# A change to a kernel

A Trainium2 kernel in raw Bass. Each change is traced through the code before it is run; then its result is given, and at the end why.

## The kernel

This version passes the check below.

~~~python
from contextlib import ExitStack
import concourse.bass as bass
import numpy as np
from concourse import mybir
F32 = mybir.dt.float32
BF16 = mybir.dt.bfloat16
I32 = mybir.dt.int32
ALU = mybir.AluOpType
ACT = mybir.ActivationFunctionType
P = 128
SQ = 32
FG = 4
HOT = 5
HG = 3
PARTS = 3
RING = 2
ROW_UNITS = 8
HIDDEN = 512
def hots(t):
    return 3 if t == 0 else HOT
def schedule(t):
    order = "c0 c1 c2 c3 c4 c5 c6 h0 c7 d" if t == 0 else "c0 h0 c1 f c2 1 c3 h1 c4 2 c5 3 c6 d"
    return [(x[0], int(x[1:] or 0)) for x in order.split()]
def units(t, kind, n_fields):
    h = hots(t)
    if kind == "h":
        return [range(a, min(a + HG, h)) for a in range(0, h, HG)]
    return [range(a, min(a + FG, n_fields)) for a in range(h, n_fields, FG)]
def slot_order(table_rows):
    by_size = sorted(range(len(table_rows)), key=lambda f: (table_rows[f], f))
    hot = sorted(by_size[:HOT])
    return hot + [f for f in range(len(table_rows)) if f not in hot]
def pick_order(fields, n_dense):
    n = len(fields)
    half = n // 2
    def row(slot_a, slot_b):
        a, b = sorted((fields[slot_a], fields[slot_b]))
        return a * (n - 1) - a * (a - 1) // 2 + b - a - 1
    order = []
    for j in range(n - 1):
        for k in range(1, half + 1):
            order.append(row(j, j + k) if j + k < n else row(j + k - n, j + 1))
    order += [n * (n - 1) // 2 + d for d in range(n_dense)]
    rows = np.array(order).reshape(-1, P).T
    columns = np.arange(HIDDEN).reshape(P, -1).T.reshape(-1)
    return rows[:, :, None], columns[None, None, :]
def lay_out_ids(ids, fields):
    of_tile = ids[:, fields].reshape(-1, P, len(fields))
    gathered = of_tile.transpose(1, 0, 2).reshape(-1, P)
    looked_up = of_tile[:, :, :HOT].transpose(0, 2, 1).reshape(-1, P)
    return np.ascontiguousarray(np.concatenate([gathered, looked_up]), dtype=np.int32)
def first_rows(_, table_rows, fields):
    begin = np.concatenate([[0], np.cumsum(table_rows)])
    return np.tile(begin[fields], (P, 1)).astype(np.int32)
def dlrm_tower(nc, dense, ids, starts, table, table_rows, fields, w1, b1, w2, b2, w3, out):
    N = starts.shape[1]
    B = dense.shape[0]
    TILES = B // P
    D = table.shape[1]
    ND = dense.shape[1]
    H1, H2 = w1.shape[2], w2.shape[1]
    DC = D // P
    Q = P // SQ
    HALF = N // 2
    F1 = N * HALF
    FC = F1 // P
    C1 = H1 // P
    C2 = H2 // P
    V = table_rows[fields[0]]
    VC = -(-V // P)
    VP = V // VC
    VH = VC // 2
    LOADS = 2 * HOT
    assert N == SQ and DC == 2 and ND == HALF and H1 == HIDDEN and VP * VC == V and VC % 2 == 0
    assert all(table_rows[f] == V for f in fields[:HOT])
    uses = [(t, kind, k) for t in range(TILES) for kind, k in schedule(t) if kind in "ch"]
    use_no = {use: n for n, use in enumerate(uses)}
    cold = [(t, k) for t in range(TILES) for k in range(len(units(t, "c", N)))]
    cold_no = {unit: n for n, unit in enumerate(cold)}
    assert all(sorted(k for kind, k in schedule(t) if kind == x) == list(range(len(units(t, x, N))))
               for t in range(TILES) for x in "ch")
    def uses_before(t):
        return sum(1 for use in uses if use[0] < t)
    def landed_count(n):
        return 16 * sum(len(units(t, "c", N)[k]) for t, k in cold[n % ROW_UNITS:n + 1:ROW_UNITS])
    with ExitStack() as ctx:
        def sb(name, shape, dt=F32):
            return ctx.enter_context(nc.sbuf_tensor(name, shape, dt))
        def psum(name, shape):
            return ctx.enter_context(nc.psum_tensor(name, shape, F32))
        def sem(name):
            return ctx.enter_context(nc.semaphore(name))
        ids_all = sb("ids_all", [P, TILES, N], I32)
        starts_sb = sb("starts_sb", [P, N], I32)
        rows_all = sb("rows_all", [P, TILES, N], I32)
        rows = [sb(f"rows{r}", [P, FG, D]) for r in range(ROW_UNITS)]
        turned = sb("turned", [P, DC, P, N])
        squares = sb("squares", [P, N * N])
        picked = sb("picked", [P, F1])
        dense_sb = sb("dense_sb", [P, TILES, ND])
        feats = sb("feats", [P, FC, P])
        hid1 = sb("hid1", [P, C1, P])
        hid2 = sb("hid2", [P, C2, P])
        y_row = [sb(f"y_row{u}", [1, P]) for u in range(2)]
        w1_sb = sb("w1_sb", [P, FC, H1])
        w2_sb = sb("w2_sb", [P, C1, H2])
        b1_sb = sb("b1_sb", [P, C1])
        ends = sb("ends", [2 * C2, P])
        ends_sb = sb("ends_sb", [P, 2 * C2])
        b2_sb = ends_sb[:, 0:C2]
        w3_sb = ends_sb[:, C2:2 * C2]
        ident = sb("ident", [P, P])
        loaded = [sb(f"loaded{u}", [VP, VH, D]) for u in range(2)]
        parts = sb("parts", [VP, PARTS, HOT, VC, D], BF16)
        hot_ids = [sb(f"hot_ids{u}", [VP, HOT, P], I32) for u in range(2)]
        one_hot = sb("one_hot", [VP, VC, HOT, P], BF16)
        row_int = sb("row_int", [VP, VC], I32)
        row_no = sb("row_no", [VP, VC])
        ring_ps = [psum(f"ring_ps{k}", [P, DC, FG, P]) for k in range(RING)]
        dots_ps = psum("dots_ps", [P, SQ, N])
        feat_ps = psum("feat_ps", [P, FC, P])
        hid1_ps = feat_ps
        hid2_ps = psum("hid2_ps", [P, FC, P])
        y_ps = hid2_ps[0:1, C2, :]
        last_feat_ps = [ring_ps[0][:, b, :, :] for b in range(2)]
        last_hid1_ps = [ring_ps[1][:, b, 0, :] for b in range(2)]
        last_hid1_ps += [dots_ps[:, b * HALF:b * HALF + FG, :].rearrange("p g f -> p (g f)") for b in range(2)]
        last_hid2_ps = [bank[:, 0, :] for bank in last_feat_ps]
        ids_landed = [sem("first_ids_landed"), sem("ids_landed")]
        rows_known = sem("rows_known")
        weights_landed = sem("weights_landed")
        ends_landed = sem("ends_landed")
        ends_turned = sem("ends_turned")
        ends_moved = sem("ends_moved")
        dense_landed = sem("dense_landed")
        ident_zero = sem("ident_zero")
        ident_ready = sem("ident_ready")
        row_ints_made = sem("row_ints_made")
        row_nos_made = sem("row_nos_made")
        table_landed = [sem(f"table_landed{u}") for u in range(2)]
        parts_made_act = sem("parts_made_act")
        parts_made_dve = sem("parts_made_dve")
        hot_ids_landed = [sem(f"hot_ids_landed{u}") for u in range(2)]
        one_hot_made = sem("one_hot_made")
        rows_landed = [sem(f"rows_landed{r}") for r in range(ROW_UNITS)]
        ring_ready = sem("ring_ready")
        ring_moved = [sem("ring_moved_dve"), sem("ring_moved_act")]
        dots_ready = sem("dots_ready")
        squared = sem("squared")
        pairs_picked = [sem("pairs_picked_act"), sem("pairs_picked_dve")]
        dense_put = sem("dense_put")
        feat_ready = sem("feat_ready")
        feat_moved = sem("feat_moved")
        last_feat_moved = sem("last_feat_moved")
        hid1_ready = sem("hid1_ready")
        hid1_moved = sem("hid1_moved")
        hid2_ready = sem("hid2_ready")
        hid2_moved = sem("hid2_moved")
        y_ready = sem("y_ready")
        y_moved = sem("y_moved")
        y_stored = [sem(f"y_stored{u}") for u in range(2)]
        hot_parts = [(t, k) for t in range(TILES) for k in range(len(units(t, "h", N)))]
        def made_by(t, k):
            return hot_parts.index((t, k)) + 1
        def table_of(j):
            first = sum(table_rows[:fields[j // 2]])
            rows_of = table[first:first + V, :].rearrange("(p c) d -> p c d", c=VC)
            return rows_of[:, j % 2 * VH:(j % 2 + 1) * VH, :]
        def part(k, j):
            return parts[:, k, j // 2, j % 2 * VH:(j % 2 + 1) * VH, :]
        def split_after(t, kind, k):
            if kind != "c":
                return []
            n = cold_no[t, k]
            return [n] if n < LOADS else []
        def pick(copy, half):
            j, end = ((0, HALF - 1), (HALF - 1, N - 1))[half]
            flat = squares[:]
            pairs = bass.AP(flat.tensor, flat.offset + (N + 1) * j + 1, [list(flat.ap[0]), [N + 1, end - j], [1, HALF]])
            return copy(picked[:, j * HALF:end * HALF].rearrange("p (j k) -> p j k", k=HALF), pairs)
        block = ctx.enter_context(nc.Block())
        n_rows = P * TILES * N // P
        ids_cold = ids[0:n_rows, :].rearrange("(p a) b -> p (a b)", p=P).rearrange("p (t f) -> p t f", f=N)
        ids_hot = ids[n_rows:, :].rearrange("(t h) s -> t (h s)", h=HOT)
        @block.sync
        def _(sp):
            def load_hot_ids(t):
                sp.dma_start(hot_ids[t % 2][:].rearrange("p h s -> p (h s)"),
                             ids_hot[t:t + 1, :].to_broadcast([VP, HOT * P])).then_inc(hot_ids_landed[t % 2], 16)
            def load_table(j):
                if j > 1:
                    sp.wait_ge(parts_made_dve, 2 * (j - 1))
                sp.dma_start(loaded[j % 2][:], table_of(j)).then_inc(table_landed[j % 2], 16)
            sp.dma_start(ids_all[:, 0:1, :], ids_cold[:, 0:1, :]).then_inc(ids_landed[0], 16)
            sp.dma_start(starts_sb[:], starts).then_inc(ids_landed[0], 16)
            sp.dma_start(ids_all[:, 1:, :], ids_cold[:, 1:, :]).then_inc(ids_landed[1], 16)
            for j in range(2):
                load_table(j)
            for t in range(2):
                load_hot_ids(t)
            for j in range(2, 6):
                load_table(j)
            with nc.allow_non_contiguous_dma(reason="a bias column for each partition, a few hundred elements"):
                sp.dma_start(ends[0:C2, :], b2.rearrange("(c p) -> c p", p=P)).then_inc(ends_landed, 16)
                sp.dma_start(ends[C2:2 * C2, :], w3.rearrange("(c p) a -> c (p a)", p=P)).then_inc(ends_landed, 16)
                sp.dma_start(b1_sb[:], b1.rearrange("(p c) -> p c", c=C1)).then_inc(weights_landed, 16)
            sp.dma_start(w1_sb[:], w1).then_inc(weights_landed, 16)
            sp.dma_start(w2_sb[:], w2.rearrange("(p c) n -> p c n", c=C1)).then_inc(weights_landed, 16)
            sp.dma_start(dense_sb[:], dense.rearrange("(t p) d -> p t d", p=P)).then_inc(dense_landed, 16)
            for j in range(6, LOADS):
                load_table(j)
            for t in range(TILES):
                if t + 2 < TILES:
                    sp.wait_ge(one_hot_made, made_by(t, len(units(t, "h", N)) - 1))
                    load_hot_ids(t + 2)
                if t:
                    sp.wait_ge(y_moved, t)
                    sp.dma_start(out[(t - 1) * P:t * P, :].rearrange("b a -> a b"), y_row[(t - 1) % 2][:]).then_inc(y_stored[(t - 1) % 2], 16)
            sp.wait_ge(y_moved, TILES)
            sp.dma_start(out[(TILES - 1) * P:, :].rearrange("b a -> a b"), y_row[(TILES - 1) % 2][:]).then_inc(y_stored[(TILES - 1) % 2], 16)
            for u in range(2):
                sp.wait_ge(y_stored[u], 16 * (TILES // 2))
        @block.gpsimd
        def _(pool):
            pool.memset(ident[:], 0.0).then_inc(ident_zero, 1)
            pool.wait_ge(ident_zero, 1)
            pool.affine_select(out=ident[:], in_=ident[:], compare_op=ALU.not_equal, fill=1.0, base=0,
                               pattern=[[-1, P]], channel_multiplier=1).then_inc(ident_ready, 1)
            pool.iota(row_int[:], [[1, VC]], base=0, channel_multiplier=VC).then_inc(row_ints_made, 1)
            for n, (t, k) in enumerate(cold):
                if k == 0 and t < 2:
                    pool.wait_ge(rows_known, t + 1)
                if n >= ROW_UNITS:
                    before = cold[n - ROW_UNITS]
                    pool.wait_ge(ring_ready, DC * (use_no[before[0], "c", before[1]] + 1))
                for a, f in enumerate(units(t, "c", N)[k]):
                    pool.indirect_dma_start(
                        rows[n % ROW_UNITS][:, a, :], None, table,
                        bass.IndirectOffsetOnAxis(ap=rows_all[:, t, f:f + 1], axis=0),
                    ).then_inc(rows_landed[n % ROW_UNITS], 16)
        @block.tensor
        def _(pe):
            def ring_free(use, c):
                if use >= RING:
                    pe.wait_ge(ring_moved[c], use + 1 - RING)
            def turn(t, k):
                use, n = use_no[t, "c", k], cold_no[t, k]
                pe.wait_ge(rows_landed[n % ROW_UNITS], landed_count(n))
                for c in range(DC):
                    ring_free(use, c)
                    for a in range(len(units(t, "c", N)[k])):
                        last = pe.transpose(ring_ps[use % RING][:, c, a, :], rows[n % ROW_UNITS][:, a, c * P:(c + 1) * P], ident[:])
                    last.then_inc(ring_ready, 1)
            def look_up(t, k):
                use = use_no[t, "h", k]
                pe.wait_ge(one_hot_made, made_by(t, k))
                if t < 2:
                    pe.wait_ge(parts_made_dve, 4 * (units(t, "h", N)[k][-1] + 1))
                for c in range(DC):
                    ring_free(use, c)
                    for a, h in enumerate(units(t, "h", N)[k]):
                        for v in range(VC):
                            for x in range(PARTS):
                                last = pe.matmul(ring_ps[use % RING][:, c, a, :], parts[:, x, h, v, c * P:(c + 1) * P],
                                                 one_hot[:, v, h, :], start=(v == 0 and x == 0),
                                                 stop=(v == VC - 1 and x == PARTS - 1))
                    last.then_inc(ring_ready, 1)
            def dots(t):
                for moved in ring_moved:
                    pe.wait_ge(moved, uses_before(t + 1))
                if t:
                    pe.wait_ge(squared, 2 * t)
                for g in range(SQ):
                    for c in range(DC):
                        for q in range(Q):
                            x = turned[:, c, g * Q + q, :]
                            last = pe.matmul(dots_ps[q * SQ:(q + 1) * SQ, g, :], x, x, start=(c == 0), stop=(c == DC - 1))
                last.then_inc(dots_ready, 1)
            def feature(n):
                for half in pairs_picked:
                    pe.wait_ge(half, n + 1)
                pe.wait_ge(dense_put, n + 1)
                if n:
                    pe.wait_ge(hid1_moved, n * C1)
                for c in range(FC):
                    last = pe.transpose(feat_ps[:, c, :], picked[:, c * P:(c + 1) * P], ident[:])
                last.then_inc(feat_ready, 1)
            def layer1(n):
                if n == 0:
                    pe.wait_ge(weights_landed, 48)
                pe.wait_ge(feat_moved, n + 1)
                for m in range(C1):
                    for c in range(FC):
                        last = pe.matmul(hid1_ps[:, m, :], w1_sb[:, c, m * P:(m + 1) * P], feats[:, c, :],
                                         start=(c == 0), stop=(c == FC - 1))
                last.then_inc(hid1_ready, 1)
            def layer2(n):
                pe.wait_ge(hid1_moved, n * C1 + C1)
                if n:
                    pe.wait_ge(y_moved, n)
                for m in range(C2):
                    for c in range(C1):
                        last = pe.matmul(hid2_ps[:, m, :], w2_sb[:, c, m * P:(m + 1) * P], hid1[:, c, :],
                                         start=(c == 0), stop=(c == C1 - 1))
                last.then_inc(hid2_ready, 1)
            def layer3(n):
                pe.wait_ge(hid2_moved, n * C2 + C2)
                for c in range(C2):
                    last = pe.matmul(y_ps, w3_sb[:, c:c + 1], hid2[:, c, :], start=(c == 0), stop=(c == C2 - 1))
                last.then_inc(y_ready, 1)
            def last_tower(n):
                half = FC // 2
                pe.wait_ge(pairs_picked[0], n + 1)
                for c in range(FC):
                    if c == 1:
                        pe.wait_ge(pairs_picked[1], n + 1)
                        pe.wait_ge(dense_put, n + 1)
                    last = pe.transpose(last_feat_ps[c // half][:, c % half, :], picked[:, c * P:(c + 1) * P], ident[:])
                    if c % half == half - 1:
                        last.then_inc(feat_ready, 1)
                for h in range(2):
                    pe.wait_ge((feat_moved, last_feat_moved)[h], (n + 1, 1)[h])
                    for m in range(C1):
                        for c in range(h * half, (h + 1) * half):
                            last = pe.matmul(last_hid1_ps[m], w1_sb[:, c, m * P:(m + 1) * P], feats[:, c, :],
                                             start=(c == 0), stop=(c == FC - 1))
                        if h:
                            last.then_inc(hid1_ready, 1)
                for c in range(C1):
                    pe.wait_ge(hid1_moved, n * C1 + c + 1)
                    for m in range(C2):
                        last = pe.matmul(last_hid2_ps[m], w2_sb[:, c, m * P:(m + 1) * P], hid1[:, c, :],
                                         start=(c == 0), stop=(c == C1 - 1))
                        if c == C1 - 1:
                            last.then_inc(hid2_ready, 1)
                pe.wait_ge(y_moved, n)
                layer3(n)
            pe.wait_ge(ident_ready, 1)
            for t in range(TILES):
                for kind, k in schedule(t):
                    if kind == "c":
                        turn(t, k)
                    elif kind == "h":
                        look_up(t, k)
                    elif kind == "f":
                        feature(t - 1)
                    elif kind == "1":
                        layer1(t - 1)
                    elif kind == "2":
                        layer2(t - 1)
                    elif kind == "3":
                        layer3(t - 1)
                    else:
                        dots(t)
                if t == 0:
                    pe.wait_ge(ends_landed, 32)
                    pe.transpose(hid2_ps[:, 0, 0:2 * C2], ends[:], ident[0:2 * C2, 0:2 * C2]).then_inc(ends_turned, 1)
            last_tower(TILES - 1)
        def move_turned(eng, copy, c, t, kind, k):
            use, slots = use_no[t, kind, k], units(t, kind, N)[k]
            eng.wait_ge(ring_ready, DC * use + (1 + c))
            copy(turned[:, c, :, slots[0]:slots[-1] + 1],
                 ring_ps[use % RING][:, c, 0:len(slots), :].rearrange("p f s -> p s f")).then_inc(ring_moved[c], 1)
        @block.vector
        def _(dve):
            def make_one_hot(t, k):
                h = units(t, "h", N)[k]
                dve.wait_ge(hot_ids_landed[t % 2], 16 * (t // 2 + 1))
                for v in range(VC):
                    last = dve.tensor_scalar(one_hot[:, v, h[0]:h[-1] + 1, :], hot_ids[t % 2][:, h[0]:h[-1] + 1, :],
                                             row_no[:, v:v + 1], None, ALU.is_equal)
                last.then_inc(one_hot_made, 1)
            def split(j):
                dve.wait_ge(parts_made_act, 2 * j + 1)
                dve.tensor_tensor(loaded[j % 2][:], loaded[j % 2][:], part(0, j), ALU.subtract).then_inc(parts_made_dve, 1)
                dve.wait_ge(parts_made_act, 2 * j + 2)
                dve.tensor_tensor(part(2, j), loaded[j % 2][:], part(1, j), ALU.subtract).then_inc(parts_made_dve, 1)
            def square(t):
                dve.wait_ge(dots_ready, t + 1)
                if t:
                    dve.wait_ge(pairs_picked[0], t)
                    dve.wait_ge(pairs_picked[1], t)
                for rows_j in (slice(0, HALF), slice(HALF, N)):
                    dve.transpose(squares[:, rows_j.start * N:rows_j.stop * N].rearrange("p (j i) -> p j i", i=N),
                                  dots_ps[:, :, rows_j].rearrange("p s j -> p j s")).then_inc(squared, 1)
                if t:
                    dve.wait_ge(feat_ready, t)
                else:
                    dve.wait_ge(dense_landed, 16)
                dve.tensor_copy(picked[:, F1 - ND:], dense_sb[:, t, :]).then_inc(dense_put, 1)
                dve.wait_ge(squared, 2 * t + 2)
                pick(dve.tensor_copy, 1).then_inc(pairs_picked[1], 1)
            def move_y(n):
                dve.wait_ge(y_ready, n + 1)
                if n > 1:
                    dve.wait_ge(y_stored[n % 2], 16 * (n // 2))
                dve.tensor_copy(y_row[n % 2][:].rearrange("a (g q) -> a q g", q=Q),
                                y_ps.rearrange("a (q g) -> a q g", q=Q)).then_inc(y_moved, 1)
            def starts_of(n):
                return starts_sb[:].rearrange("p (a f) -> p a f", a=1).to_broadcast([P, n, N])
            dve.wait_ge(ids_landed[0], 32)
            dve.tensor_tensor(rows_all[:, 0:1, :], ids_all[:, 0:1, :], starts_of(1), ALU.add).then_inc(rows_known, 1)
            dve.wait_ge(ids_landed[1], 16)
            dve.tensor_tensor(rows_all[:, 1:, :], ids_all[:, 1:, :], starts_of(TILES - 1), ALU.add).then_inc(rows_known, 1)
            dve.wait_ge(row_ints_made, 1)
            dve.tensor_copy(row_no[:], row_int[:]).then_inc(row_nos_made, 1)
            dve.wait_ge(row_nos_made, 1)
            make_one_hot(0, 0)
            for t in range(TILES):
                if t == 1:
                    make_one_hot(1, 1)
                for kind, k in schedule(t):
                    if kind in "ch":
                        move_turned(dve, dve.tensor_copy, 0, t, kind, k)
                        for j in split_after(t, kind, k):
                            split(j)
                    if kind == "h" and t + 1 < TILES and not (t == 0 and k):
                        dve.wait_ge(ring_ready, DC * use_no[t, "h", k] + DC)
                        make_one_hot(t + 1, k)
                    if kind == "3":
                        move_y(t - 1)
                    if kind == "d":
                        square(t)
            n = TILES - 1
            dve.wait_ge(feat_ready, TILES + 1)
            dve.tensor_copy(feats[:, FC // 2:, :], last_feat_ps[1][:, 0:FC // 2, :]).then_inc(last_feat_moved, 1)
            dve.wait_ge(hid2_ready, TILES + 1)
            dve.tensor_scalar(hid2[:, 1, :], last_hid2_ps[1], b2_sb[:, 1:2], 0.0, ALU.add, ALU.max).then_inc(hid2_moved, 1)
            move_y(n)
        @block.scalar
        def _(act):
            def split(j):
                act.wait_ge(table_landed[j % 2], 16 * (j // 2 + 1))
                act.copy(part(0, j), loaded[j % 2][:]).then_inc(parts_made_act, 1)
                act.wait_ge(parts_made_dve, 2 * j + 1)
                act.copy(part(1, j), loaded[j % 2][:]).then_inc(parts_made_act, 1)
            def pick_first(t):
                act.wait_ge(squared, 2 * t + 2)
                if t:
                    act.wait_ge(feat_ready, t)
                pick(act.copy, 0).then_inc(pairs_picked[0], 1)
            def move_feature(n):
                act.wait_ge(feat_ready, n + 1)
                act.copy(feats[:], feat_ps[:]).then_inc(feat_moved, 1)
            def relu1(n):
                act.wait_ge(hid1_ready, n + 1)
                for m in range(C1):
                    act.activation(hid1[:, m, :], hid1_ps[:, m, :], ACT.Relu, bias=b1_sb[:, m:m + 1]).then_inc(hid1_moved, 1)
            def relu2(n):
                act.wait_ge(hid2_ready, n + 1)
                for m in range(C2):
                    act.activation(hid2[:, m, :], hid2_ps[:, m, :], ACT.Relu, bias=b2_sb[:, m:m + 1]).then_inc(hid2_moved, 1)
            for t in range(TILES):
                for kind, k in schedule(t):
                    if kind in "ch":
                        move_turned(act, act.copy, 1, t, kind, k)
                        for j in split_after(t, kind, k):
                            split(j)
                    elif kind == "f":
                        move_feature(t - 1)
                    elif kind == "1":
                        if t == 1:
                            act.wait_ge(weights_landed, 48)
                        relu1(t - 1)
                    elif kind == "2":
                        relu2(t - 1)
                    elif kind == "d":
                        pick_first(t)
                if t == 0:
                    act.wait_ge(ends_turned, 1)
                    act.copy(ends_sb[:], hid2_ps[:, 0, 0:2 * C2]).then_inc(ends_moved, 1)
                    act.wait_ge(ends_moved, 1)
            n = TILES - 1
            act.wait_ge(feat_ready, TILES)
            act.copy(feats[:, 0:FC // 2, :], last_feat_ps[0][:, 0:FC // 2, :]).then_inc(feat_moved, 1)
            for m in range(C1):
                act.wait_ge(hid1_ready, TILES + m)
                act.activation(hid1[:, m, :], last_hid1_ps[m], ACT.Relu, bias=b1_sb[:, m:m + 1]).then_inc(hid1_moved, 1)
            act.wait_ge(hid2_ready, TILES)
            act.activation(hid2[:, 0, :], last_hid2_ps[0], ACT.Relu, bias=b2_sb[:, 0:1]).then_inc(hid2_moved, 1)
def kernel(**inputs):
    import numpy as _np
    import concourse.bacc as _bacc
    from concourse import mybir as _mybir
    from concourse.bass_utils import run_bass_kernel_spmd as _run
    nc = _bacc.Bacc("TRN2", target_bir_lowering=False, num_devices=1)
    n_tables = sum(name.startswith("tbl_") for name in inputs)
    laid = {name: _np.ascontiguousarray(a) for name, a in inputs.items()}
    tables = [laid.pop(f"tbl_{f}") for f in range(n_tables)]
    table_rows = [a.shape[0] for a in tables]
    fields = slot_order(table_rows)
    laid["table"] = _np.concatenate(tables, axis=0)
    laid["ids"] = _np.ascontiguousarray(lay_out_ids(laid["ids"], fields))
    laid["starts"] = _np.ascontiguousarray(first_rows(laid["ids"].shape[1], table_rows, fields))
    n_samples, n_dense = laid["dense_ctx"].shape
    laid["dense_ctx"] = _np.ascontiguousarray(
        laid["dense_ctx"].reshape(n_samples // P, SQ, P // SQ, n_dense).transpose(0, 2, 1, 3).reshape(n_samples, n_dense))
    laid["W_top1"] = _np.ascontiguousarray(laid["W_top1"][pick_order(fields, n_dense)])
    arrays = {f"in_{name}": a for name, a in laid.items()}
    arg = {
        name: nc.dram_tensor(f"in_{name}", a.shape, _mybir.dt.from_np(a.dtype), kind="ExternalInput").ap()
        for name, a in laid.items()
    }
    out = nc.dram_tensor("out_0", (n_samples, 1), _mybir.dt.float32, kind="ExternalOutput").ap()
    dlrm_tower(nc, arg["dense_ctx"], arg["ids"], arg["starts"], arg["table"], table_rows, fields,
               arg["W_top1"], arg["b_top1"], arg["W_top2"], arg["b_top2"], arg["W_top3"], out)
    r = _run(nc, [arrays], core_ids=[0])
    return r.results[0]["out_0"]
~~~

## The check

Each version is built for the chip and then run in the instruction-level simulator with its race detector on. The run must end, and the outputs must be finite and agree with the reference within bounds. A version can fail by a data race, a semaphore race, a deadlock, NaN or inf, wrong values, a read of memory that it has not written, or a refusal by the build. The simulator fills memory that was never written with NaN and refuses most reads of bytes that still belong to an earlier tile.

## Change 1, to the kernel above

~~~diff
--- before.py
+++ after.py
@@ -12,20 +12,38 @@
 FG = 4
 HOT = 5
 HG = 3
+LOADED = 3
 PARTS = 3
 RING = 2
-ROW_UNITS = 8
+UNITS = 8
 HIDDEN = 512
 def hots(t):
     return 3 if t == 0 else HOT
-def schedule(t):
-    order = "c0 c1 c2 c3 c4 c5 c6 h0 c7 d" if t == 0 else "c0 h0 c1 f c2 1 c3 h1 c4 2 c5 3 c6 d"
+def schedule(t, n_tiles):
+    if t == 0:
+        order = "c0 c1 c2 c3 c4 c5 l0 l1 l2 c6 c7"
+    elif t == 1:
+        order = "d0 l0 d1 d2 l1 d3 d4 l2 d5 d6 l3 d7 l4 c0 c1 f c2 c3 c4 c5 c6 c7 1"
+    elif t < n_tiles:
+        order = "d0 l0 d1 d2 l1 d3 d4 2 l2 d5 d6 l3 3 d7 l4 c0 c1 f c2 c3 c4 c5 c6 c7 1"
+    else:
+        order = "d0 d1 d2 2 d3 d4 d5 3 d6 d7"
     return [(x[0], int(x[1:] or 0)) for x in order.split()]
 def units(t, kind, n_fields):
     h = hots(t)
     if kind == "h":
         return [range(a, min(a + HG, h)) for a in range(0, h, HG)]
-    return [range(a, min(a + FG, n_fields)) for a in range(h, n_fields, FG)]
+    n = n_fields - h
+    sizes = [n // UNITS + (k < n % UNITS) for k in range(UNITS)]
+    return [range(h + sum(sizes[:k]), h + sum(sizes[:k + 1])) for k in range(UNITS)]
+def ring_uses(t, n_tiles, n_fields):
+    for kind, k in schedule(t, n_tiles):
+        if kind == "c":
+            yield "c", k
+        if kind == "l":
+            for u, slots in enumerate(units(t, "h", n_fields)):
+                if k == slots[-1]:
+                    yield "h", u
 def slot_order(table_rows):
     by_size = sorted(range(len(table_rows)), key=lambda f: (table_rows[f], f))
     hot = sorted(by_size[:HOT])
@@ -71,18 +89,19 @@
     VP = V // VC
     VH = VC // 2
     LOADS = 2 * HOT
+    DG = SQ // 8
     assert N == SQ and DC == 2 and ND == HALF and H1 == HIDDEN and VP * VC == V and VC % 2 == 0
     assert all(table_rows[f] == V for f in fields[:HOT])
-    uses = [(t, kind, k) for t in range(TILES) for kind, k in schedule(t) if kind in "ch"]
+    uses = [(t, kind, k) for t in range(TILES) for kind, k in ring_uses(t, TILES, N)]
     use_no = {use: n for n, use in enumerate(uses)}
     cold = [(t, k) for t in range(TILES) for k in range(len(units(t, "c", N)))]
     cold_no = {unit: n for n, unit in enumerate(cold)}
-    assert all(sorted(k for kind, k in schedule(t) if kind == x) == list(range(len(units(t, x, N))))
-               for t in range(TILES) for x in "ch")
+    assert all(max(map(len, units(t, "c", N))) <= FG for t in range(TILES))
+    USES = UNITS + -(-HOT // HG)
     def uses_before(t):
         return sum(1 for use in uses if use[0] < t)
     def landed_count(n):
-        return 16 * sum(len(units(t, "c", N)[k]) for t, k in cold[n % ROW_UNITS:n + 1:ROW_UNITS])
+        return 16 * sum(len(units(t, "c", N)[k]) for t, k in cold[n % UNITS:n + 1:UNITS])
     with ExitStack() as ctx:
         def sb(name, shape, dt=F32):
             return ctx.enter_context(nc.sbuf_tensor(name, shape, dt))
@@ -93,7 +112,7 @@
         ids_all = sb("ids_all", [P, TILES, N], I32)
         starts_sb = sb("starts_sb", [P, N], I32)
         rows_all = sb("rows_all", [P, TILES, N], I32)
-        rows = [sb(f"rows{r}", [P, FG, D]) for r in range(ROW_UNITS)]
+        rows = [sb(f"rows{r}", [P, FG, D]) for r in range(UNITS)]
         turned = sb("turned", [P, DC, P, N])
         squares = sb("squares", [P, N * N])
         picked = sb("picked", [P, F1])
@@ -110,7 +129,7 @@
         b2_sb = ends_sb[:, 0:C2]
         w3_sb = ends_sb[:, C2:2 * C2]
         ident = sb("ident", [P, P])
-        loaded = [sb(f"loaded{u}", [VP, VH, D]) for u in range(2)]
+        loaded = [sb(f"loaded{u}", [VP, VH, D]) for u in range(LOADED)]
         parts = sb("parts", [VP, PARTS, HOT, VC, D], BF16)
         hot_ids = [sb(f"hot_ids{u}", [VP, HOT, P], I32) for u in range(2)]
         one_hot = sb("one_hot", [VP, VC, HOT, P], BF16)
@@ -137,12 +156,12 @@
         ident_ready = sem("ident_ready")
         row_ints_made = sem("row_ints_made")
         row_nos_made = sem("row_nos_made")
-        table_landed = [sem(f"table_landed{u}") for u in range(2)]
+        table_landed = [sem(f"table_landed{u}") for u in range(LOADED)]
         parts_made_act = sem("parts_made_act")
         parts_made_dve = sem("parts_made_dve")
         hot_ids_landed = [sem(f"hot_ids_landed{u}") for u in range(2)]
         one_hot_made = sem("one_hot_made")
-        rows_landed = [sem(f"rows_landed{r}") for r in range(ROW_UNITS)]
+        rows_landed = [sem(f"rows_landed{r}") for r in range(UNITS)]
         ring_ready = sem("ring_ready")
         ring_moved = [sem("ring_moved_dve"), sem("ring_moved_act")]
         dots_ready = sem("dots_ready")
@@ -168,11 +187,9 @@
             return rows_of[:, j % 2 * VH:(j % 2 + 1) * VH, :]
         def part(k, j):
             return parts[:, k, j // 2, j % 2 * VH:(j % 2 + 1) * VH, :]
-        def split_after(t, kind, k):
-            if kind != "c":
-                return []
-            n = cold_no[t, k]
-            return [n] if n < LOADS else []
+        def split_after(t, k):
+            n = cold_no[t, k] + 1
+            return [n] if n < UNITS else range(n, LOADS) if n == UNITS else []
         def pick(copy, half):
             j, end = ((0, HALF - 1), (HALF - 1, N - 1))[half]
             flat = squares[:]
@@ -188,27 +205,26 @@
                 sp.dma_start(hot_ids[t % 2][:].rearrange("p h s -> p (h s)"),
                              ids_hot[t:t + 1, :].to_broadcast([VP, HOT * P])).then_inc(hot_ids_landed[t % 2], 16)
             def load_table(j):
-                if j > 1:
-                    sp.wait_ge(parts_made_dve, 2 * (j - 1))
-                sp.dma_start(loaded[j % 2][:], table_of(j)).then_inc(table_landed[j % 2], 16)
+                if j >= LOADED:
+                    sp.wait_ge(parts_made_dve, 2 * (j + 1 - LOADED))
+                sp.dma_start(loaded[j % LOADED][:], table_of(j)).then_inc(table_landed[j % LOADED], 16)
             sp.dma_start(ids_all[:, 0:1, :], ids_cold[:, 0:1, :]).then_inc(ids_landed[0], 16)
             sp.dma_start(starts_sb[:], starts).then_inc(ids_landed[0], 16)
+            load_table(0)
+            load_table(1)
+            load_hot_ids(0)
+            load_table(2)
             sp.dma_start(ids_all[:, 1:, :], ids_cold[:, 1:, :]).then_inc(ids_landed[1], 16)
-            for j in range(2):
-                load_table(j)
-            for t in range(2):
-                load_hot_ids(t)
-            for j in range(2, 6):
+            load_hot_ids(1)
+            for j in range(3, LOADS):
                 load_table(j)
             with nc.allow_non_contiguous_dma(reason="a bias column for each partition, a few hundred elements"):
                 sp.dma_start(ends[0:C2, :], b2.rearrange("(c p) -> c p", p=P)).then_inc(ends_landed, 16)
                 sp.dma_start(ends[C2:2 * C2, :], w3.rearrange("(c p) a -> c (p a)", p=P)).then_inc(ends_landed, 16)
                 sp.dma_start(b1_sb[:], b1.rearrange("(p c) -> p c", c=C1)).then_inc(weights_landed, 16)
+            sp.dma_start(dense_sb[:], dense.rearrange("(t p) d -> p t d", p=P)).then_inc(dense_landed, 16)
             sp.dma_start(w1_sb[:], w1).then_inc(weights_landed, 16)
             sp.dma_start(w2_sb[:], w2.rearrange("(p c) n -> p c n", c=C1)).then_inc(weights_landed, 16)
-            sp.dma_start(dense_sb[:], dense.rearrange("(t p) d -> p t d", p=P)).then_inc(dense_landed, 16)
-            for j in range(6, LOADS):
-                load_table(j)
             for t in range(TILES):
                 if t + 2 < TILES:
                     sp.wait_ge(one_hot_made, made_by(t, len(units(t, "h", N)) - 1))
@@ -230,81 +246,88 @@
             for n, (t, k) in enumerate(cold):
                 if k == 0 and t < 2:
                     pool.wait_ge(rows_known, t + 1)
-                if n >= ROW_UNITS:
-                    before = cold[n - ROW_UNITS]
+                if n >= UNITS:
+                    before = cold[n - UNITS]
                     pool.wait_ge(ring_ready, DC * (use_no[before[0], "c", before[1]] + 1))
                 for a, f in enumerate(units(t, "c", N)[k]):
                     pool.indirect_dma_start(
-                        rows[n % ROW_UNITS][:, a, :], None, table,
+                        rows[n % UNITS][:, a, :], None, table,
                         bass.IndirectOffsetOnAxis(ap=rows_all[:, t, f:f + 1], axis=0),
-                    ).then_inc(rows_landed[n % ROW_UNITS], 16)
+                    ).then_inc(rows_landed[n % UNITS], 16)
         @block.tensor
         def _(pe):
-            def ring_free(use, c):
+            def at(count, step, t, i):
+                return count if i is None else i * step + (count - t * step)
+            def ring_free(use, c, t, i):
                 if use >= RING:
-                    pe.wait_ge(ring_moved[c], use + 1 - RING)
-            def turn(t, k):
-                use, n = use_no[t, "c", k], cold_no[t, k]
-                pe.wait_ge(rows_landed[n % ROW_UNITS], landed_count(n))
+                    pe.wait_ge(ring_moved[c], at(use + 1 - RING, USES, t, i))
+            def turn(k, t, i):
+                use, slots = use_no[t, "c", k], units(t, "c", N)[k]
+                pe.wait_ge(rows_landed[k], at(landed_count(cold_no[t, k]), 16 * len(slots), t, i))
                 for c in range(DC):
-                    ring_free(use, c)
-                    for a in range(len(units(t, "c", N)[k])):
-                        last = pe.transpose(ring_ps[use % RING][:, c, a, :], rows[n % ROW_UNITS][:, a, c * P:(c + 1) * P], ident[:])
+                    ring_free(use, c, t, i)
+                    for a in range(len(slots)):
+                        last = pe.transpose(ring_ps[use % RING][:, c, a, :], rows[k][:, a, c * P:(c + 1) * P], ident[:])
                     last.then_inc(ring_ready, 1)
-            def look_up(t, k):
-                use = use_no[t, "h", k]
-                pe.wait_ge(one_hot_made, made_by(t, k))
+            def look_up(h, t, i):
+                u = h // HG
+                use, slots = use_no[t, "h", u], units(t, "h", N)[u]
+                if h == slots[0]:
+                    pe.wait_ge(one_hot_made, at(made_by(t, u), len(units(t, "h", N)), t, i))
                 if t < 2:
-                    pe.wait_ge(parts_made_dve, 4 * (units(t, "h", N)[k][-1] + 1))
+                    pe.wait_ge(parts_made_dve, 4 * h + 4)
                 for c in range(DC):
-                    ring_free(use, c)
-                    for a, h in enumerate(units(t, "h", N)[k]):
-                        for v in range(VC):
-                            for x in range(PARTS):
-                                last = pe.matmul(ring_ps[use % RING][:, c, a, :], parts[:, x, h, v, c * P:(c + 1) * P],
-                                                 one_hot[:, v, h, :], start=(v == 0 and x == 0),
-                                                 stop=(v == VC - 1 and x == PARTS - 1))
-                    last.then_inc(ring_ready, 1)
-            def dots(t):
-                for moved in ring_moved:
-                    pe.wait_ge(moved, uses_before(t + 1))
-                if t:
-                    pe.wait_ge(squared, 2 * t)
-                for g in range(SQ):
+                    if h == slots[0]:
+                        ring_free(use, c, t, i)
+                    for v in range(VC):
+                        for x in range(PARTS):
+                            last = pe.matmul(ring_ps[use % RING][:, c, h - slots[0], :], parts[:, x, h, v, c * P:(c + 1) * P],
+                                             one_hot[:, v, h, :], start=(v == 0 and x == 0),
+                                             stop=(v == VC - 1 and x == PARTS - 1))
+                    if h == slots[-1]:
+                        last.then_inc(ring_ready, 1)
+            def dots(k, t, i):
+                if k == 0:
+                    for moved in ring_moved:
+                        pe.wait_ge(moved, at(uses_before(t), USES, t, i))
+                    if t > 1:
+                        pe.wait_ge(squared, at(2 * (t - 1), 2, t, i))
+                for g in range(k * DG, (k + 1) * DG):
                     for c in range(DC):
                         for q in range(Q):
                             x = turned[:, c, g * Q + q, :]
                             last = pe.matmul(dots_ps[q * SQ:(q + 1) * SQ, g, :], x, x, start=(c == 0), stop=(c == DC - 1))
-                last.then_inc(dots_ready, 1)
-            def feature(n):
+                if (k + 1) * DG == SQ:
+                    last.then_inc(dots_ready, 1)
+            def feature(t, i):
                 for half in pairs_picked:
-                    pe.wait_ge(half, n + 1)
-                pe.wait_ge(dense_put, n + 1)
-                if n:
-                    pe.wait_ge(hid1_moved, n * C1)
+                    pe.wait_ge(half, at(t, 1, t, i))
+                pe.wait_ge(dense_put, at(t, 1, t, i))
+                if t > 1:
+                    pe.wait_ge(hid1_moved, at((t - 1) * C1, C1, t, i))
                 for c in range(FC):
                     last = pe.transpose(feat_ps[:, c, :], picked[:, c * P:(c + 1) * P], ident[:])
                 last.then_inc(feat_ready, 1)
-            def layer1(n):
-                if n == 0:
+            def layer1(t, i):
+                if t == 1:
                     pe.wait_ge(weights_landed, 48)
-                pe.wait_ge(feat_moved, n + 1)
+                pe.wait_ge(feat_moved, at(t, 1, t, i))
                 for m in range(C1):
                     for c in range(FC):
                         last = pe.matmul(hid1_ps[:, m, :], w1_sb[:, c, m * P:(m + 1) * P], feats[:, c, :],
                                          start=(c == 0), stop=(c == FC - 1))
                 last.then_inc(hid1_ready, 1)
-            def layer2(n):
-                pe.wait_ge(hid1_moved, n * C1 + C1)
-                if n:
-                    pe.wait_ge(y_moved, n)
+            def layer2(t, i):
+                pe.wait_ge(hid1_moved, at((t - 1) * C1, C1, t, i))
+                if t > 2:
+                    pe.wait_ge(y_moved, at(t - 2, 1, t, i))
                 for m in range(C2):
                     for c in range(C1):
                         last = pe.matmul(hid2_ps[:, m, :], w2_sb[:, c, m * P:(m + 1) * P], hid1[:, c, :],
                                          start=(c == 0), stop=(c == C1 - 1))
                 last.then_inc(hid2_ready, 1)
-            def layer3(n):
-                pe.wait_ge(hid2_moved, n * C2 + C2)
+            def layer3(t, i):
+                pe.wait_ge(hid2_moved, at((t - 1) * C2, C2, t, i))
                 for c in range(C2):
                     last = pe.matmul(y_ps, w3_sb[:, c:c + 1], hid2[:, c, :], start=(c == 0), stop=(c == C2 - 1))
                 last.then_inc(y_ready, 1)
@@ -334,31 +357,37 @@
                         if c == C1 - 1:
                             last.then_inc(hid2_ready, 1)
                 pe.wait_ge(y_moved, n)
-                layer3(n)
+                layer3(n + 2, None)
             pe.wait_ge(ident_ready, 1)
-            for t in range(TILES):
-                for kind, k in schedule(t):
+            def period(t, i=None):
+                for kind, k in schedule(t, TILES):
                     if kind == "c":
-                        turn(t, k)
-                    elif kind == "h":
-                        look_up(t, k)
+                        turn(k, t, i)
+                    elif kind == "l":
+                        look_up(k, t, i)
+                    elif kind == "d":
+                        dots(k, t, i)
                     elif kind == "f":
-                        feature(t - 1)
+                        feature(t, i)
                     elif kind == "1":
-                        layer1(t - 1)
+                        layer1(t, i)
                     elif kind == "2":
-                        layer2(t - 1)
-                    elif kind == "3":
-                        layer3(t - 1)
+                        layer2(t, i)
                     else:
-                        dots(t)
-                if t == 0:
-                    pe.wait_ge(ends_landed, 32)
-                    pe.transpose(hid2_ps[:, 0, 0:2 * C2], ends[:], ident[0:2 * C2, 0:2 * C2]).then_inc(ends_turned, 1)
+                        layer3(t, i)
+            period(0)
+            pe.wait_ge(ends_landed, 32)
+            pe.transpose(hid2_ps[:, 0, 0:2 * C2], ends[:], ident[0:2 * C2, 0:2 * C2]).then_inc(ends_turned, 1)
+            period(1)
+            for t in range(2, TILES):
+                period(t)
+            period(TILES)
             last_tower(TILES - 1)
         def move_turned(eng, copy, c, t, kind, k):
             use, slots = use_no[t, kind, k], units(t, kind, N)[k]
             eng.wait_ge(ring_ready, DC * use + (1 + c))
+            if t and kind == "h" and k == 0:
+                eng.wait_ge(dots_ready, t)
             copy(turned[:, c, :, slots[0]:slots[-1] + 1],
                  ring_ps[use % RING][:, c, 0:len(slots), :].rearrange("p f s -> p s f")).then_inc(ring_moved[c], 1)
         @block.vector
@@ -372,9 +401,9 @@
                 last.then_inc(one_hot_made, 1)
             def split(j):
                 dve.wait_ge(parts_made_act, 2 * j + 1)
-                dve.tensor_tensor(loaded[j % 2][:], loaded[j % 2][:], part(0, j), ALU.subtract).then_inc(parts_made_dve, 1)
+                dve.tensor_tensor(loaded[j % LOADED][:], loaded[j % LOADED][:], part(0, j), ALU.subtract).then_inc(parts_made_dve, 1)
                 dve.wait_ge(parts_made_act, 2 * j + 2)
-                dve.tensor_tensor(part(2, j), loaded[j % 2][:], part(1, j), ALU.subtract).then_inc(parts_made_dve, 1)
+                dve.tensor_tensor(part(2, j), loaded[j % LOADED][:], part(1, j), ALU.subtract).then_inc(parts_made_dve, 1)
             def square(t):
                 dve.wait_ge(dots_ready, t + 1)
                 if t:
@@ -406,21 +435,27 @@
             dve.tensor_copy(row_no[:], row_int[:]).then_inc(row_nos_made, 1)
             dve.wait_ge(row_nos_made, 1)
             make_one_hot(0, 0)
+            make_one_hot(1, 1)
+            split(0)
             for t in range(TILES):
-                if t == 1:
-                    make_one_hot(1, 1)
-                for kind, k in schedule(t):
-                    if kind in "ch":
-                        move_turned(dve, dve.tensor_copy, 0, t, kind, k)
-                        for j in split_after(t, kind, k):
+                for kind, k in ring_uses(t, TILES, N):
+                    if kind == "h" and k == 0:
+                        if t > 1:
+                            move_y(t - 2)
+                        if t + 1 < TILES:
+                            dve.wait_ge(ring_ready, DC * use_no[t, "h", k] + DC)
+                            make_one_hot(t + 1, k)
+                    move_turned(dve, dve.tensor_copy, 0, t, kind, k)
+                    if kind == "h" and k == 0 and t:
+                        square(t - 1)
+                    if kind == "c":
+                        for j in split_after(t, k):
                             split(j)
-                    if kind == "h" and t + 1 < TILES and not (t == 0 and k):
-                        dve.wait_ge(ring_ready, DC * use_no[t, "h", k] + DC)
-                        make_one_hot(t + 1, k)
-                    if kind == "3":
-                        move_y(t - 1)
-                    if kind == "d":
-                        square(t)
+                    if kind == "c" and k == 1 and 0 < t < TILES - 1:
+                        dve.wait_ge(ring_ready, DC * use_no[t, "h", 1] + DC)
+                        make_one_hot(t + 1, 1)
+            move_y(TILES - 2)
+            square(TILES - 1)
             n = TILES - 1
             dve.wait_ge(feat_ready, TILES + 1)
             dve.tensor_copy(feats[:, FC // 2:, :], last_feat_ps[1][:, 0:FC // 2, :]).then_inc(last_feat_moved, 1)
@@ -430,10 +465,10 @@
         @block.scalar
         def _(act):
             def split(j):
-                act.wait_ge(table_landed[j % 2], 16 * (j // 2 + 1))
-                act.copy(part(0, j), loaded[j % 2][:]).then_inc(parts_made_act, 1)
+                act.wait_ge(table_landed[j % LOADED], 16 * (j // LOADED + 1))
+                act.copy(part(0, j), loaded[j % LOADED][:]).then_inc(parts_made_act, 1)
                 act.wait_ge(parts_made_dve, 2 * j + 1)
-                act.copy(part(1, j), loaded[j % 2][:]).then_inc(parts_made_act, 1)
+                act.copy(part(1, j), loaded[j % LOADED][:]).then_inc(parts_made_act, 1)
             def pick_first(t):
                 act.wait_ge(squared, 2 * t + 2)
                 if t:
@@ -450,26 +485,29 @@
                 act.wait_ge(hid2_ready, n + 1)
                 for m in range(C2):
                     act.activation(hid2[:, m, :], hid2_ps[:, m, :], ACT.Relu, bias=b2_sb[:, m:m + 1]).then_inc(hid2_moved, 1)
+            split(0)
             for t in range(TILES):
-                for kind, k in schedule(t):
-                    if kind in "ch":
-                        move_turned(act, act.copy, 1, t, kind, k)
-                        for j in split_after(t, kind, k):
+                if t > 1:
+                    relu2(t - 2)
+                for kind, k in ring_uses(t, TILES, N):
+                    move_turned(act, act.copy, 1, t, kind, k)
+                    if kind == "h" and k == 0 and t:
+                        pick_first(t - 1)
+                    if kind == "c":
+                        for j in split_after(t, k):
                             split(j)
-                    elif kind == "f":
+                    if kind == "c" and k == 1 and t:
                         move_feature(t - 1)
-                    elif kind == "1":
-                        if t == 1:
-                            act.wait_ge(weights_landed, 48)
-                        relu1(t - 1)
-                    elif kind == "2":
-                        relu2(t - 1)
-                    elif kind == "d":
-                        pick_first(t)
                 if t == 0:
                     act.wait_ge(ends_turned, 1)
                     act.copy(ends_sb[:], hid2_ps[:, 0, 0:2 * C2]).then_inc(ends_moved, 1)
                     act.wait_ge(ends_moved, 1)
+                else:
+                    if t == 1:
+                        act.wait_ge(weights_landed, 48)
+                    relu1(t - 1)
+            relu2(TILES - 2)
+            pick_first(TILES - 1)
             n = TILES - 1
             act.wait_ge(feat_ready, TILES)
             act.copy(feats[:, 0:FC // 2, :], last_feat_ps[0][:, 0:FC // 2, :]).then_inc(feat_moved, 1)
~~~

### Trace

1. Hunks in order.
- Constants: `LOADED = 3` is new, and `ROW_UNITS` becomes `UNITS = 8`.
- `schedule(t, n_tiles)`: dots of tile t-1 move into period t, cut into d0..d7; look-ups become per-slot l0..l4.
- `units`: eight balanced cold units per tile. `ring_uses` gives the order of ring uses.
- `loaded` and `table_landed`: two become three. `split_after` shifts by one.
- SP: reordered loads, and a new wait in `load_table`.
- Pool: renaming only.
- PE: `at`, new arguments, new wait counts, `period`.
- `move_turned`: new wait on `dots_ready`.
- DVE: `make_one_hot(1, 1)` and `split(0)` in front; `move_y` and `square` moved.
- ACT: `split(0)` in front; `relu2`, `pick_first`, `move_feature`, `relu1` moved.

2. Shapes. Tile 0 has h=3, n=29: sizes 4,4,4,4,4,3,3,3 over slots 3..31. Later tiles have h=5, n=27: 4,4,4,3,3,3,3,3. All fit FG=4, and every tile has 8 units, so `rows_landed[k]` with `cold[n % UNITS:n + 1:UNITS]` names the same k in every tile. `i` is always None, so `at` returns its count. No `ROW_UNITS` remains.

3. Ring order. Tile 0 yields c0..c5 h0 c6 c7, 9 uses; later tiles yield h0 h1 c0..c7, 10 uses, as `h` is emitted at l2 and l4. PE increments `ring_ready` at `h == slots[-1]`, c=0 then c=1, and only dots and tower matmuls lie between. That matches `DC * use + (1 + c)`. `ring_free` at the first slot covers both banks until the move. Each slot's group ends before the next slot's start in that bank, so the clearing of written-bits, which the Trainium skill's PSUM page gives per bank and quadrant, harms no open sum. Dots between slots use other banks.

4. Does a move overwrite `turned` while dots of the previous tile read it? In period t the first ring use is h0, where both engines run `eng.wait_ge(dots_ready, t)`. `dots_ready` rises once per period, at d7: period 1 gives 1, period TILES gives TILES. Every later move follows h0 on its own engine. Does this block PE before d7? l3 needs `ring_moved` >= use(h1)-1, which is all of tile t-1 and already required at d0. Only c0 needs h0 moved, and d7 precedes it. No cycle.

5. One-hot counts. `hot_parts` numbers (0,0)=1, (1,0)=2, (1,1)=3. The DVE now makes (0,0), (1,1), and only then (1,0). PE's l0 in period 1 waits for 2, which (1,1) meets before (1,0) exists. Can l0 read slots 0..2 still holding tile 0? PE runs d0 first: `pe.wait_ge(moved, at(uses_before(t), ...))` with 9. The DVE's ninth move is c7, and `make_one_hot(1, 0)` stands before its h0 move. The skill's TensorE page states that the DVE queue is strict FIFO, and these instructions increment on completion, so move c7's increment covers (1,0). The short count is made good by d0. l3 waits 3, and by then all three are made.
Does (1,1) disturb tile 0? It writes slots 3,4; tile 0 reads 0..2. Its ids come from `load_hot_ids(1)`, issued by SP before any waiting load.
From tile 2: (2,0) makes 4, (2,1) after c1 makes 5, in index order. Overwrites wait for `ring_ready` of h0 or h1. SP's reload for tile 3 waits 3, so both users of `hot_ids[1]` have finished.

6. Table splits. Prologue gives 0; after c0..c6 come 1..7; after c7 come 8 and 9; later tiles give none. `load_table(3)` waits `parts_made_dve` 2, split 0 finished, buffer 0; load 9 waits 14, split 6. `table_landed[j % 3]` waits 16, 32, and so on, and each reload follows its predecessor's split, so no two loads share a semaphore in flight. l2 of tile 0 waits 12, splits 0..5, met after c4's move. l4 of tile 1 waits 20, met after c7. Both engines take splits in the same order, and part handshakes are unchanged. Weights follow load 9, which needs only cold moves of tile 0, so no loop.

7. Dots against squares. In period t, d0 waits `squared` 2(t-1); square(t-2) runs in DVE period t-1. Period 2 waits 2; period TILES waits 2(TILES-1). `square(t-1)` waits `dots_ready` t, the pick counts t-1 and `feat_ready` t-1, all from period t-1. `pick_first(t-1)` waits 2t, given by the square. `dense_landed` is waited by square(0).

8. Tower order. f in period t waits picks t and `hid1_moved` (t-1)*C1, guarding the bank shared as `hid1_ps`. ACT moves it after c1, and layer1 waits `feat_moved` t. In period t+1 layer2 waits t*C1; ACT's `relu2` is first in its period; layer3 waits t*C2; `move_y(t-1)` waits `y_ready` t. Could DVE's early `move_y` lock the ring? "3" precedes d7 and needs no move of period t; l2 and l3 need only tile t-1 moved. `relu2` likewise waits on "2" after d4. No deadlock. Layer2's next write waits `y_moved`, so `y_ps` is not overwritten while read.
Could SP stall? Ids of tile t+1 load in SP iteration t-1, behind `y_moved` t-2, which DVE gives in period t-1. That precedes the need.

9. The end. Period TILES does dots, layer2, layer3; DVE runs `move_y(TILES - 2)`, `square(TILES - 1)`; ACT the matching `relu2`, `pick_first`. In `last_tower`, `feat_ready` goes TILES-1 to TILES and TILES+1; `hid1_ready` reaches TILES+m; `hid2_ready` was TILES-1, then TILES and TILES+1. These equal the waits. `layer3(n + 2, None)` waits (n+1)*C2, the old value. Ring and dots banks are free: d0 waited for all moves, and the picks follow the transposes out of `dots_ps`.

10. Operands and space. No new operand kind appears. `bufs` growth is one `[VP, VH, D]` buffer; V is not printed, so the total cannot be formed, but the third buffer is small beside `turned` and `rows`. PSUM stays at 8 banks. Row reuse on Pool waits PE's `ring_ready`, which follows the reads.

11. Weighing. No fault is found. The riskiest access is l0 of tile 1 reading `one_hot` under a count met by the wrong part; d0's wait for nine DVE moves closes it. The remaining doubts are a detector that would not credit that indirect order, and the unprinted V for space. The forecast is that the version will pass.

Verdict before the run: it passes the check (chance of passing: 85 in 100).

### Result

The version passed the check. It also gave the right result on a Trainium2 chip.

## Why change 1 passed

A near version deadlocked:

~~~text
DeadlockException: Deadlock detected!
simulate(): machine quiescent with 45 timeline(s) still parked — deadlock:
  core 0 I-11444: parked on SemWait { wait: SyncWait { sync_type: semaphore, id: 118, ant_name: Some("hot_ids_landed1"), wait_mode: sem_ge_imm, wait_value: Some(16), wait_reg: None }, receive_overhead_ns: 7 }
  core 0 I-12312: parked on SemWait { wait: SyncWait { sync_type: semaphore, id: 116, ant_name: Some("parts_made_dve"), wait_mode: sem_ge_imm, wait_value: Some(1), wait_reg: None }, receive_overhead_ns: 8 }
[cut]
~~~

From that version to this one:

~~~diff
--- before.py
+++ after.py
@@ -216,8 +216,6 @@
             load_table(2)
             sp.dma_start(ids_all[:, 1:, :], ids_cold[:, 1:, :]).then_inc(ids_landed[1], 16)
-            for j in range(3, 6):
-                load_table(j)
             load_hot_ids(1)
-            for j in range(6, LOADS):
+            for j in range(3, LOADS):
                 load_table(j)
             with nc.allow_non_contiguous_dma(reason="a bias column for each partition, a few hundred elements"):
~~~

SP issues in program order, so a load parked on `sp.wait_ge(parts_made_dve, 2 * (j + 1 - LOADED))` holds back everything after it. The change put `make_one_hot(1, 1)` in front of `split(0)` on the DVE, and that call waits for `hot_ids_landed[1]` to reach 16. With `LOADED = 3`, loads 0, 1 and 2 wait for nothing, while load 3 waits for `parts_made_dve` 2, which only `split(0)` on the DVE supplies. The line that keeps this right is `load_hot_ids(1)` standing ahead of `for j in range(3, LOADS)`.

The near version ran `for j in range(3, 6)` first. SP then stood at load 3, the DVE stood in `make_one_hot(1, 1)`, and neither could release the other. The message shows I-11444 on `hot_ids_landed1` at 16, the DVE's wait. I-12312 on `parts_made_dve` at 1 is likely ACT in its own `split(0)`, at `act.wait_ge(parts_made_dve, 2 * j + 1)`. SP's own wait for 2 is not in the printed part.

The rule comes from the code's order of waits, confirmed by the message.

In the kernel before the change, both hot-id loads preceded the first waiting table load, and `make_one_hot(1, 1)` ran only at t == 1.

The trace in hindsight. The forecast was right. Step 5 decided it with "issued by SP before any waiting load", though it did not follow the loop through `split(0)`, and step 11 ranked another access as riskiest.

Step 6 is false in "which needs only cold moves of tile 0": load 9 waits for 14, through split 6, and that also stands behind the DVE's `make_one_hot(1, 1)` and its wait for `hot_ids_landed[1]`.

Step 7 is false in "all from period t-1": `dots_ready` t is raised by d7 of period t.

Step 10 guessed "small beside `turned` and `rows`" without V printed. The result settles that doubt about space, and step 11's doubt about the detector crediting the indirect `one_hot` order.

To carry over. When a wait on a late-issued load is moved ahead of work that frees buffers for the same DMA queue, check that the awaited load is issued before the first load on that queue that waits for the freed buffer.
